# A change to a kernel

A Trainium2 kernel in Tile. Each change is traced through the code before it is run; then its result is given, and at the end why.

## The inputs

From the reference program:

~~~python
kernel_name = 'mk_gnn_preln_d1_gnn_r16_5f8bbf'
~~~

The reference program's inputs, by name, type and shape:

~~~text
x: float32 [6250, 256]
src: int32 [100000]
dst: int32 [100000]
L0_gnn_W1_self: float32 [256, 512]
L0_gnn_W1_neigh: float32 [256, 512]
L0_gnn_b1: float32 [512]
L0_gnn_W2_pool: float32 [512, 512]
L0_gnn_b2_pool: float32 [512]
L0_gnn_W2_self: float32 [512, 512]
L0_gnn_W2_neigh: float32 [512, 512]
L0_gnn_b2: float32 [512]
L0_gnn_W3_neigh: float32 [512, 512]
L0_gnn_b3: float32 [512]
L0_gnn_W4_self: float32 [512, 512]
L0_gnn_W4_neigh: float32 [512, 512]
L0_gnn_b4: float32 [512]
L0_gnn_W_fc: float32 [512, 256]
L0_gnn_b_fc: float32 [256]
~~~

## The kernel

This version passes the check below. Parts that the changes do not touch are left out, as marked.

~~~python
import math
from contextlib import ExitStack
import concourse.bass as bass
import concourse.tile as tile
from concourse import mybir
from concourse.masks import make_identity
from concourse._compat import with_exitstack
F32 = mybir.dt.float32
BF16 = mybir.dt.bfloat16
F16 = mybir.dt.float16
F8 = mybir.dt.float8e4
I32 = mybir.dt.int32
# ... lines 13 to 15 left out
PSUM = bass.MemoryType.PSUM
# ... lines 17 to 21 left out
BLOCKS = (52, 100, 220, 180, 130, 100)
# ... lines 23 to 64 left out
):
# ... lines 66 to 79 left out
    assert NT % LG == 0 and FO == FI and 2 * FO == FH and E % 16 == 0 and sum(BLOCKS) == T
# ... lines 81 to 92 left out
    for tb in BLOCKS:
        offs.append(offs[-1] + tb * P)
    NB = len(BLOCKS)
# ... lines 96 to 133 left out
    assert all(tb % 2 == 0 for tb in BLOCKS)
    kept = [tb // 2 + 1 for tb in BLOCKS]
# ... lines 136 to 144 left out
    with tc.tile_pool(name="pads", bufs=1) as pp:
# ... lines 146 to 159 left out
        for b, n in enumerate(kept):
# ... lines 161 to 180 left out
    LOOKS = ((0, 13), (13, 25), (25, 37), (37, NT))
# ... lines 182 to 188 left out
    at = 0
    for g0, g1 in g_of:
        m_at.append(at)
        at += g1 - g0 + 1
# ... lines 193 to 207 left out
    def product(wp, pst, psm, w, rhs, put):
        k_n = w.shape[1] // P
        for m in range(w.shape[0] // P):
# ... lines 211 to 217 left out
            pm = bank(psm, "pm", "pm_w", (rhs.shape[2],))
# ... lines 219 to 223 left out
    def bias_rows(psm, b, rhs, put, *more):
        pm = bank(psm, "pm", "pm_b", (rhs.shape[2],))
# ... lines 226 to 250 left out
    def merged(*lists):
        keyed = [((i + 1.0) / len(l), n, i, f) for n, l in enumerate(lists)
                 for i, f in enumerate(l)]
        return [f for _, _, _, f in sorted(keyed, key=lambda v: v[:3])]
# ... lines 255 to 289 left out
    def build_narrow(d, keys, pool, psb, copies):
# ... lines 291 to 293 left out
        for v in range(WT2):
# ... lines 295 to 308 left out
            def run(v=v):
# ... lines 310 to 326 left out
                def look(n):
                    s0, s1 = LOOKS[n]
                    at = NW1 + len(LOOKS) * (d - H1) + n
                    many = pool.tile([P, 13, P], BF16, name="many", bufs=1)
                    nc.scalar.activation(many[:, : s1 - s0, :], A[:, s0:s1, :], AF.Relu,
                                         bias=less, accum_out=most[:, at : at + 1])
# ... lines 333 to 342 left out
    class Hub:
# ... lines 344 to 359 left out
        def rest(self):
            at = set(self.hot_at[: self.hot])
            return [(None if i in at else w[0], w[1])
                    for i, w in enumerate(self.work) if i >= self.done]
# ... lines 364 to 372 left out
    def sums(pool, psg, table, F, srcT, keyT, jb, h, done, deep, hub, wait=0, counts=0, todo=None, rest=0,
# ... lines 374 to 380 left out
        before = hub.done
# ... lines 382 to 393 left out
        for g in range(g_of[h][0], NG):
            pg = bank(psg, "pg", "pg", (2 * F if wide else F + counts,))
            n = min(G, T - g * G)
            for k in range(n):
# ... lines 398 to 413 left out
                at = j - j0 + 1
                if at > wait:
                    hub.advance(before + math.ceil((len(hub.work) - before) * (at - wait)
# ... lines 417 to 419 left out
                for i, t in enumerate(list(pair)):
# ... lines 421 to 423 left out
                    if next(t[0], None) is None:
                        pair.remove(t)
                if aside and next(aside[0], None) is None:
# ... lines 427 to 441 left out
        while aside:
            for _ in aside.pop(0):
                pass
        for t in [t for t, _ in pair] + list(todo):
            for _ in t:
                pass
# ... lines 448 to 482 left out
    def kept_row(b, t, whole, half):
# ... lines 484 to 486 left out
        nc.vector.tensor_scalar(t, t, -(BLOCKS[b] / 2.0 - 1.0), None, op0=ALU.add)
        nc.vector.tensor_tensor(t, t, half, op=ALU.max)
    def segments():
# ... lines 490 to 492 left out
        for b, tb in enumerate(BLOCKS):
            t0 = offs[b] // P
            for flat, put in ((sflat, srcI), (dflat, dstI)):
                nc.sync.dma_start(
                    put[:, t0 : t0 + tb],
                    flat[offs[b] : offs[b + 1]].rearrange("(p t) -> p t", t=tb),
                )
        for _ in range(60):
# ... lines 501 to 504 left out
        for b, tb in enumerate(BLOCKS):
            t0 = offs[b] // P
            sl_ = slice(t0, t0 + tb)
            nc.vector.memset(same[:, t0 : t0 + 1], 0.0)
            nc.vector.tensor_copy(rows_df[:, b : b + 1], dstF[:, t0 : t0 + 1])
            nc.vector.tensor_copy(rows_dl[:, b : b + 1], dstF[:, t0 + tb - 1 : t0 + tb])
# ... lines 511 to 541 left out
    with ExitStack() as pro:
        pst = pro.enter_context(tc.tile_pool(name="pst0", bufs=3, space=PSUM))
        psm = pro.enter_context(tc.tile_pool(name="psm0", bufs=3, space=PSUM))
# ... lines 545 to 607 left out
        sel = [ep.tile([P, n], F32, name=f"sel{c}")
               for c, n in enumerate((RB1, *(NC - 1) * (RB * P - RB1,)))]
# ... lines 610 to 626 left out
        pc = bank(psm, "pm", "pc_c", (NC,))
# ... lines 628 to 655 left out
        def row_begins(b0, b1, cs):
            pa = bank(psm, "pm", "pa", (RB, 2))
# ... lines 658 to 665 left out
        def check_room():
            pr_ = bank(psm, "pm", "pr_s", (NC * P,))
# ... lines 668 to 734 left out
        def tail_keys():
# ... lines 736 to 740 left out
            pb = bank(psm, "pm", "pb_f", (nw,))
# ... lines 742 to 786 left out
        def products1():
            yield from product(ep, pst, psm, W1_self, w2p, Wa)
            yield from product(ep, pst, psm, W1_neigh, w2p, Wb)
            yield from bias_rows(psm, b1c, w2p, crow, b2p)
# ... lines 791 to 805 left out
        for g in range(len(groups)):
# ... lines 807 to 809 left out
            next(steps, None)
# ... lines 811 to 814 left out
        for _ in steps:
            pass
# ... lines 817 to 827 left out
    with ExitStack() as on:
        pst = on.enter_context(tc.tile_pool(name="pst1", bufs=1, space=PSUM))
        psm = on.enter_context(tc.tile_pool(name="psm1", bufs=1, space=PSUM))
        psg = on.enter_context(tc.tile_pool(name="psg1", bufs=2, space=PSUM))
        psd = on.enter_context(tc.tile_pool(name="psd1", bufs=2, space=PSUM))
        wk = on.enter_context(tc.tile_pool(name="fl1", bufs=2))
        def h0_row(s):
            return Z1[:, s, :]
        def done1(d, acc):
            r = rmean[:, d : d + 1]
            nc.vector.tensor_copy(deg[:, d : d + 1], acc[:, FI : FI + 1])
            nc.vector.tensor_scalar_max(r, acc[:, FI : FI + 1], 1.0)
            nc.vector.reciprocal(r, r)
            o = only[:, d : d + 1]
            nc.vector.tensor_scalar(o, acc[:, FI + 1 : FI + 2], float(P), None, op0=ALU.mult)
            nc.vector.tensor_add(o, o, acc[:, FI + 2 : FI + 3])
            m1 = wk.tile([P, FI], F32, name="m1")
            nc.scalar.activation(m1, acc[:, :FI], AF.Copy, scale=r)
            yield 1
            yield 1
            yield 1
            pt = bank(pst, "pt", "pt_m", (2 * KI, P))
            for k in range(KI):
                for part in range(3):
                    c = part * FI + k * P
                    nc.tensor.matmul(pt[:, k, :], Z1[:, d, c : c + P], ident_b,
                                     start=(part == 0), stop=(part == 2))
            for k in range(KI):
                nc.tensor.transpose(pt[:, KI + k, :], m1[:, k * P : (k + 1) * P], ident)
            th = wk.tile([P, 2 * KI, P], F32, name="th")
            nc.scalar.copy(th, pt)
            nc.sync.dma_start(tab_t[d].rearrange("p (k n) -> p k n", n=P), th)
            yield 1
            yield 1
            yield 1
            yield 1
            ph = bank(psm, "pm", "pm_hp")
            for k in range(KI):
                nc.tensor.matmul(ph, th[:, k, :], Wa[:, k, :], start=(k == 0), stop=False)
            yield 1
            for k in range(KI):
                nc.tensor.matmul(ph, th[:, KI + k, :], Wb[:, k, :], start=False,
                                 stop=(k == KI - 1))
            hp = wk.tile([P, FH], F32, name="hpf")
            nc.vector.tensor_add(hp, ph, crow)
            nc.scalar.activation(hp, hp, AF.Relu)
            nc.sync.dma_start(tab_p[d * P : (d + 1) * P, :], hp)
        todo = []
        As.append(wk.tile([P, NT, P], F8, name="A1", bufs=1))
        builds = [None] + [build(d, As[d % 2], (sk1, mk1, 0), bpool, psb1) for d in range(1, H1)]
        denses = [dense(range(NT), lambda s, A=As[d % 2]: A[:, s, :], h0_row, FI, psd,
                        lambda acc, d=d: todo.append(done1(d, acc)), extra=3)
                  for d in range(H1)]
        work = []
        for d in range(H1):
            work += merged(denses[d], builds[d + 1]) if d + 1 < H1 else denses[d]
        hub = Hub(made.rest() + work)
        sums(wk, psg, tab_h, FI, srcT, keyT, JC * P, H1, done1, 14, hub, counts=3, todo=todo, rest=24,
             aside=[segments()])
    layer1.close()
    def node_rows(pool, psm):
        def t(w=NT, dt=F32):
            return pool.tile([P, w], dt, name="nr%d" % next(names))
        names = iter(range(99))
        inc, exc, end, beg = t(), t(), t(), t()
        nc.vector.tensor_tensor_scan(inc, deg, deg, 0.0, op0=ALU.add, op1=ALU.max)
        nc.vector.tensor_sub(exc, inc, deg)
        diff = t(P)
        nc.gpsimd.iota(diff, pattern=[[1, P]], base=0, channel_multiplier=-1,
                       allow_small_or_imprecise_dtypes=True)
        nc.vector.tensor_scalar(diff, diff, 0.0, None, op0=ALU.is_gt)
        ones = t(P)
        nc.vector.memset(ones, 1.0)
        ps = bank(psm, "pm", "ps_n", (NT,))
        nc.tensor.matmul(ps, ones, exc, start=True, stop=False)
        nc.tensor.matmul(ps, diff, deg, start=False, stop=True)
        nc.vector.tensor_copy(beg, ps)
        nc.vector.tensor_add(end, beg, deg)
        d1, has = t(), t()
        nc.vector.tensor_scalar(d1, deg, 1.0, None, op0=ALU.add)
        nc.vector.reciprocal(rgcn, d1)
        nc.vector.tensor_scalar(has, deg, 0.0, None, op0=ALU.is_gt)
        yield
# ... lines 911 to 917 stand in the diff
            nc.vector.scalar_tensor_tensor(ok, q, 0.0, has, op0=ALU.is_ge, op1=ALU.mult)
            nc.vector.scalar_tensor_tensor(ok, beg, float(offs[b + 1]), ok, op0=ALU.is_lt,
                                           op1=ALU.mult)
            nc.vector.tensor_mul(q, q, ok)
            yield
            nc.vector.tensor_scalar(pI, q, 1.0 / tb, None, op0=ALU.mult)
            nc.vector.tensor_copy(pF, pI)
            nc.vector.scalar_tensor_tensor(t_, pF, -float(tb), q, op0=ALU.mult, op1=ALU.add)
            nc.vector.tensor_scalar(off, t_, 0.0, None, op0=ALU.is_lt)
            nc.vector.tensor_sub(pF, pF, off)
            nc.vector.scalar_tensor_tensor(t_, off, float(tb), t_, op0=ALU.mult, op1=ALU.add)
            yield
            nc.vector.tensor_scalar(off, t_, float(tb), None, op0=ALU.is_ge)
            nc.vector.tensor_add(pF, pF, off)
            nc.vector.scalar_tensor_tensor(t_, off, -float(tb), t_, op0=ALU.mult, op1=ALU.add)
            yield
            kept_row(b, t_, pI, off)
            nc.vector.scalar_tensor_tensor(t_, t_, float(P), pF, op0=ALU.mult, op1=ALU.add)
            yield
            nc.vector.scalar_tensor_tensor(off, pF, float(tb), beg, op0=ALU.mult,
                                           op1=ALU.subtract)
            nc.vector.tensor_scalar(off, off, -float(offs[b]), None, op0=ALU.is_ge)
            nc.vector.tensor_scalar(pF, pF, float(kept[b] * P + 1), None, op0=ALU.add)
            nc.vector.tensor_sub(pF, pF, t_)
            nc.vector.tensor_mul(pF, pF, off)
            nc.vector.tensor_add(t_, t_, pF)
            yield
            nc.vector.tensor_scalar(t_, t_, float(run_at[b]), None, op0=ALU.add)
            nc.vector.tensor_sub(off, only, t_)
            nc.vector.tensor_mul(off, off, lone)
            nc.vector.tensor_add(t_, t_, off)
            nc.vector.tensor_scalar(t_, t_, -z, None, op0=ALU.add)
            nc.vector.tensor_mul(t_, t_, ok)
            nc.vector.tensor_scalar(rows_of[b], t_, z, None, op0=ALU.add)
            yield
        for k in range(4):
            over = t()[:1, :]
            nc.vector.memset(over, 0.0)
            if k % 2:
                nc.vector.tensor_tensor(over[:, H1 : NT - 1], lim[:, k, H1 : NT - 1],
                                        beg[:1, H1 + 1 :], op=ALU.is_lt)
            else:
                nc.vector.tensor_tensor(over[:, H1:], lim[:, k, H1:], beg[:1, H1:], op=ALU.is_gt)
            nc.vector.tensor_reduce(bad[:1, 4 + k : 5 + k], over, AX.X, ALU.max)
    span3 = ctx.enter_context(tc.tile_pool(name="span3", bufs=1))
    jb = g_of[H3][0] * G
    srcE = span3.tile([P, T - jb], I32, name="srcE")
    nc.scalar.dma_start(srcE, stash_e[0, :, jb - JC * P : T - JC * P].bitcast(I32))
    keyE = span3.tile([P, T - jb], F32, name="keyE")
    nc.scalar.dma_start(keyE, stash_e[1, :, jb - JC * P : T - JC * P])
    acc3 = [span3.tile([P, FH], F32, name=f"acc3_{d}") for d in range(H3)]
    begun = set()
    def add3(d, v):
        if d in begun:
            nc.vector.tensor_add(acc3[d], acc3[d], v)
        else:
            begun.add(d)
            nc.scalar.copy(acc3[d], v)
    with tc.tile_pool(name="fl2c", bufs=1) as ck, ExitStack() as late:
        pst = psm = late.enter_context(tc.tile_pool(name="pst2", bufs=3, space=PSUM))
        one_tag[id(pst)] = "pw"
        psd = late.enter_context(tc.tile_pool(name="psd2", bufs=2, space=PSUM))
        psb = late.enter_context(tc.tile_pool(name="psb2", bufs=2, space=PSUM))
        psr = late.enter_context(tc.tile_pool(name="psr2", bufs=1, space=PSUM))
        usA = ck.tile([P, KI, FH], F32, name="usA")
        usB = ck.tile([P, KI, FH], F32, name="usB")
        un = ck.tile([P, KH, FH], F32, name="unf")
        skR = ck.tile([P, RB * P - RB1], F32, name="skR")
        mkR = ck.tile([P, RB * P - RB1], F32, name="mkR")
        nc.scalar.dma_start(skR, stash_k[:, 0, RB1:])
        nc.scalar.dma_start(mkR, stash_k[:, 1, RB1:])
        keepT = ck.tile([P, NB, P], F32, name="keepTf")
        contT = ck.tile([P, NB, P], F32, name="contTf")
        xmore = late.enter_context(tc.tile_pool(name="xrows2", bufs=3))
        def chains():
            for b in range(NB):
                rows = bank(pst, "pt", "rowsf", (2, P))
                for i, v in enumerate((rows_df, rows_dl)):
                    nc.tensor.transpose(rows[:, i, :], v[:, b : b + 1].to_broadcast([P, P]),
                                        ident)
# ... lines 998 to 1007 left out
        def products2(wp):
            wfc = load_w(wp, W_fc, KH, FO, "wfcf")
            b1c, b2c, b3c, b4c = (load_col(wp, b, f"col{i}")
                                  for i, b in enumerate((b1, b2, b3, b4)))
# ... lines 1012 to 1018 left out
            def prod(w, rhs, put):
                return product(wp, pst, psm, w, rhs, put)
# ... lines 1021 to 1027 left out
            yield from bias_rows(psm, b1c, us, b1r)
            yield from bias_rows(psm, b2c, V, b2r, b1r)
            yield from bias_rows(psm, b4c, wfc, b4r, bfc)
            yield from bias_rows(psm, b3c, B4, qrow, b2r)
            nc.vector.tensor_add(qrow[:, :FO], qrow[:, :FO], b4r)
        wk = late.enter_context(tc.tile_pool(name="fl2", bufs=2))
        top = late.enter_context(ExitStack())
        wpool = top.enter_context(tc.tile_pool(name="fw2", bufs=1))
        def carry(b, last):
# ... lines 1037 to 1057 left out
            for _ in range(4):
                yield
            pc = bank(psm, "pm", "pcf")
            for k in range(KH):
                nc.tensor.transpose(pc[:, k * P : (k + 1) * P], cT[:, k, :], ident)
            for _ in range(3):
# ... lines 1064 to 1066 left out
            for _ in range(4):
# ... lines 1068 to 1070 left out
            for b in range(b_of[d][0], b_of[d][1] + 1):
                t = wk.tile([P, FH], F32, name="tot", bufs=4)
                nc.gpsimd.indirect_dma_start(
                    out=t, out_offset=None, in_=rows2[0 : run_at[b] + n_of[b], :],
                    in_offset=bass.IndirectOffsetOnAxis(ap=rows_of[b][:, d : d + 1], axis=0),
                )
                tots.append(t)
            th = wk.tile([P, 2 * KI, P], F32, name="th2", bufs=4)
            nc.scalar.dma_start(th, tab_t[d].rearrange("p (k n) -> p k n", n=P))
            return tots, th
        def done2(d):
            tots, th = totals(d)
            for _ in range(6):
                yield
            hm = tots[0]
            for t in tots[1:]:
                nc.vector.tensor_tensor(hm, hm, t, op=ALU.max)
            yield
            pt = bank(pst, "pt", "pt_hTf", (KH, P))
            for j in range(KH):
                nc.tensor.transpose(pt[:, j, :], hm[:, j * P : (j + 1) * P], ident)
            yield
            hT = wk.tile([P, KH, P], F32, name="hTf")
            nc.scalar.copy(hT, pt)
            yield
            pm = bank(psm, "pm", "pm_prf")
            for k in range(KI):
                nc.tensor.matmul(pm, th[:, k, :], usA[:, k, :], start=(k == 0), stop=False)
            yield
            for k in range(KI):
                nc.tensor.matmul(pm, th[:, KI + k, :], usB[:, k, :], start=False, stop=False)
            yield
            for c in range(KH):
                nc.tensor.matmul(pm, hT[:, c, :], un[:, c, :], start=False, stop=(c == KH - 1))
                if c == 1:
                    yield
            yield
            yield
            yield
            r3 = early_pool[0].tile([P, 3 * FH], BF16, name="r3", bufs=2 * BATCH + 1)
            hi, mid, lo = (r3[:, i * FH : (i + 1) * FH] for i in range(3))
            nc.scalar.copy(hi, pm)
            yield
            nc.tensor.matmul(pm, minus_b, hi, start=False, stop=True, skip_group_check=True)
            yield
            nc.scalar.copy(mid, pm)
            yield
            nc.tensor.matmul(pm, minus_b, mid, start=False, stop=True, skip_group_check=True)
            yield
            nc.scalar.copy(lo, pm)
            nc.scalar.dma_start(tab_r[d * P : (d + 1) * P, :], r3)
            if EARLY[0] <= d < EARLY[1]:
                ready.append((d, r3))
                if len(ready) == BATCH or d == EARLY[0]:
                    early_products()
            yield
        BATCH = 4
        ready = []
        early = Hub()
        early_pool = []
        summed = []
        def take_sums():
            while summed:
                add3(*summed.pop(0))
        def early_products():
            batch = dict(ready)
            ss = sorted(batch)
            ready.clear()
            for d in range(H3):
                got = {}
                def load(d=d, got=got):
                    got[0] = early_pool[0].tile([P, BATCH, P], F8, name="ae", bufs=16)
                    nc.sync.dma_start(got[0][:, : len(ss), :].bitcast(BF16),
                                      tab_a[d, :, ss[0] : ss[-1] + 1, :])
                work = dense(ss, lambda s, got=got: got[0][:, s - ss[0], :],
                             lambda s: batch[s], FH, psd, lambda v, d=d: summed.append((d, v)),
                             own=d)
                def then(w):
                    take_sums()
                    w()
# ... lines 1151 to 1158 stand in the diff
            [w for d in ds for w in build_narrow(d, (skR, mkR, RB1), wk, psb, copies)]
            for ds in (range(H1, H3), range(H3, H4))
        )
        hub = Hub(first + rest, 12)
        def step(put, held, st, row):
            nc.vector.scalar_tensor_tensor(put, held, st, row, op0=ALU.mult, op1=ALU.max)
        def stored(b, r0, rows):
            n = rows.shape[1]
            nc.sync.dma_start(
                runs[b][r0 * P : (r0 + n) * P, :].rearrange("(g p) f -> p g f", p=P), rows)
        tiles, begun2, begun_at = [], 0, 0
        ends = []
        now = []
        at = 0
        for b in reversed(range(NB)):
            tb = BLOCKS[b]
            t0 = offs[b] // P
            run = psr.tile([P, FH], F32, name="run")
            for s0 in range(0, tb, G2):
                X = (xmore if at // G2 % 2 else xpool).tile([P, G2, FH], F32, name="X2")
                for k in range(G2):
                    t = t0 + s0 + k
                    nc.gpsimd.indirect_dma_start(
                        out=X[:, k, :], out_offset=None, in_=tab_p,
                        in_offset=bass.IndirectOffsetOnAxis(ap=srcI[:, t : t + 1], axis=0),
                    )
                    row, st = X[:, k, :], same[:, t : t + 1]
                    if s0 + G2 >= tb:
                        step(row, X[:, 0, :] if k else run, st, row)
                        if k:
                            stored(b, s0 // 2, X)
                    elif k == 0 and s0:
                        step(run, run, st, row)
                    elif k:
                        held = run if s0 else X[:, 0, :]
                        if s0 == 0:
                            step(run, held, st, row)
                        step(X[:, 0, :], row, st, held)
                        if s0:
                            step(run, run, st, row)
                        stored(b, s0 // 2, X[:, :1, :])
                    at += 1
                    if at > 8:
# ... lines 1202 to 1207 stand in the diff
                        top.close()
                        early_pool.append(
                            top.enter_context(tc.tile_pool(name="early3", bufs=1)))
                    if at <= EARLY_AT:
                        hub.advance(math.ceil(len(first) * max(0, at - 16) / (EARLY_AT - 16)))
                    else:
                        hub.advance(len(first) + math.ceil(
                            len(rest) * (at - EARLY_AT) / (T - 100 - EARLY_AT)))
                    early.advance(early.done + math.ceil(early.left() / 32))
                    if s0 + k > 2 and ends and next(ends[0], 0) == 0:
                        ends.pop(0)
                        tiles += [d for d in reversed(range(NT)) if b_of[d][0] == last_b]
                    if (tiles and not ends and at >= begun_at + 11
                            and begun2 < NT * (at - FIRST_AT) / (T - 20 - FIRST_AT)):
                        begun_at = at
                        now.append(done2(tiles.pop(0)))
                        begun2 += 1
                    for g in list(now):
                        if next(g, 0) == 0:
                            now.remove(g)
            end = carry(b, X[:, 1, :])
# ... lines 1229 to 1234 stand in the diff
        while tiles or now:
            if tiles and len(now) < 2:
                now.append(done2(tiles.pop(0)))
            for g in list(now):
                if next(g, 0) == 0:
                    now.remove(g)
        for f in copies:
            f()
        early.advance(len(early.work))
        take_sums()
        nc.vector.tensor_scalar(most[:, :NW1], most[:, :NW1], less, None, op0=ALU.add)
        nc.vector.tensor_reduce(bad[:, 3:4], most, AX.X, ALU.max)
        nc.vector.tensor_scalar(bad[:, 3:4], bad[:, 3:4], 0.0, None, op0=ALU.is_gt)
    upto2.close()
    def stream(pool, chunks):
        got = {}
        where = {(d, s): i for i, (d, s0, s1) in enumerate(chunks) for s in range(s0, s1)}
        def load(i):
            if i >= len(chunks):
                return
            d, s0, s1 = chunks[i]
            got[i] = pool.tile([P, 7, P], F8, name="ac", bufs=5)
            t = got[i][:, : s1 - s0, :]
            nc.scalar.dma_start(t.bitcast(BF16), tab_a[d, :, s0:s1, :])
        for i in range(4):
            load(i)
        def block(d, s):
            i = where[d, s]
            if s == chunks[i][1]:
                load(i + 4)
            return got[i][:, s - chunks[i][1], :]
        return block
    def resident(pool, table, F, s0, s1):
        zt = pool.tile([P, s1 - s0, 3 * F], BF16, name=f"zt{s0}", bufs=1)
        nc.sync.dma_start(zt, table[s0 * P : s1 * P, :].rearrange("(c p) f -> p c f", p=P))
        return {s: zt[:, s - s0, :] for s in range(s0, s1)}
    with ExitStack() as on:
        psd = on.enter_context(tc.tile_pool(name="psd3", bufs=2, space=PSUM))
        psg = on.enter_context(tc.tile_pool(name="psg3", bufs=3, space=PSUM))
        psm = on.enter_context(tc.tile_pool(name="psm3", bufs=2, space=PSUM))
        zk = on.enter_context(tc.tile_pool(name="fz4", bufs=1))
        Z4 = {}
        z4_kept = ((13, 20), (20, 27), (27, 34), (34, 41), (41, 45))
        z4_late = ((0, 7), (7, 13), (45, NT))
        for s0, s1 in z4_kept:
            zt = zk.tile([P, s1 - s0, 3 * FO], BF16, name=f"zt{s0}", bufs=1)
            Z4.update({s: zt[:, s - s0, :] for s in range(s0, s1)})
        with tc.tile_pool(name="fl3", bufs=2) as wk:
            def done3(d, acc):
                q = wk.tile([P, FH], F32, name="q", bufs=2)
                if d < H3:
                    nc.vector.tensor_add(q, acc, acc3[d])
                    nc.vector.scalar_tensor_tensor(q, q, rgcn[:, d : d + 1], qrow,
                                                   op0=ALU.mult, op1=ALU.add)
                else:
                    if d in Z3:
                        z = Z3[d]
                    else:
                        z = wk.tile([P, 3 * FH], BF16, name="zown", bufs=2)
                        nc.sync.dma_start(z, tab_r[d * P : (d + 1) * P, :])
                        yield 1
                        yield 1
                        yield 1
                    own = bank(psm, "pm", "pm_own")
                    for part in range(3):
                        nc.tensor.matmul(own, ident_b, z[:, part * FH : (part + 1) * FH],
                                         start=(part == 0), stop=(part == 2))
                    yield 1
                    nc.vector.tensor_add(acc, acc, own)
                    nc.vector.scalar_tensor_tensor(q, acc, rgcn[:, d : d + 1], qrow,
                                                   op0=ALU.mult, op1=ALU.add)
                q3 = Z4[d] if d in Z4 else wk.tile([P, 3 * FO], BF16, name="q3")
                parts(q[:, FO:], FO, q3)
                nc.sync.dma_start(tab_s[d * P : (d + 1) * P, :], q3)
                nc.sync.dma_start(xq[d * P : (d + 1) * P, :], q[:, :FO])
                yield 1
            late = ((EARLY[1], 44), (44, NT), (0, EARLY[0]))
            Z3 = {}
            for s0, s1 in late:
                Z3.update(resident(wk, tab_r, FH, s0, s1))
# ... lines 1315 to 1322 left out
        with tc.tile_pool(name="fl4", bufs=2) as wk:
# ... lines 1324 to 1380 left out
):
# ... lines 1382 to 1402 left out
    psm = ctx.enter_context(tc.tile_pool(name="psm", bufs=4, space=PSUM))
# ... lines 1404 to 1423 left out
    before = const.tile([P, P], F32, name="before")
    nc.vector.tensor_scalar(before, diff, 0.0, None, op0=ALU.is_gt)
# ... lines 1426 to 1438 left out
    with tc.tile_pool(name="edges", bufs=1) as ep:
# ... lines 1440 to 1469 left out
        with tc.tile_pool(name="sort", bufs=1) as sp:
# ... lines 1471 to 1537 left out
    with tc.tile_pool(name="cm", bufs=1) as cp:
# ... lines 1539 to 1583 left out
    with tc.tile_pool(name="ln", bufs=3) as lp:
# ... lines 1585 to 1645 left out
    def carry(last, run, F, op):
        with tc.tile_pool(name="carry", bufs=1) as cp:
# ... lines 1648 to 1652 left out
            pc = psm.tile([P, F], F32, tag="pm", name="pc")
# ... lines 1654 to 1696 left out
    def self_part():
        with tc.tile_pool(name="self", bufs=2) as sp:
            for i0 in range(0, NT, 4):
# ... lines 1700 to 1706 left out
                for c in range(KH):
                    pm = psm.tile([P, 4, P], F32, tag="pm", name="pm_self")
# ... lines 1709 to 1717 left out
    def weight_products():
        with tc.tile_pool(name="wt", bufs=1) as wp:
# ... lines 1720 to 1724 left out
            def product(w, rhs, put):
                for m in range(KH):
# ... lines 1727 to 1734 left out
                    pm = psm.tile([P, f], F32, tag="pm", name="pm_w")
# ... lines 1736 to 1745 left out
            pq = psm.tile([P, FH], F32, tag="pm", name="pq")
            bias_rows(pq, b3c, B4)
            nc.scalar.copy(qrow, pq)
            pb = psm.tile([P, FO], F32, tag="pm", name="pb")
# ... lines 1750 to 1755 left out
            pv = psm.tile([P, FH], F32, tag="pm", name="pv")
# ... lines 1757 to 1780 left out
    def node_rows():
        with tc.tile_pool(name="nr", bufs=1) as np_:
            c = np_.tile([P, NT], F32, name="c")
            nc.vector.tensor_copy(c, hist)
            inc = np_.tile([P, NT], F32, name="inc")
            nc.vector.tensor_tensor_scan(inc, c, c, 0.0, op0=ALU.add, op1=ALU.max)
            exc = np_.tile([P, NT], F32, name="exc")
            nc.vector.tensor_sub(exc, inc, c)
            ps = psh.tile([P, NT], F32, tag="ph", name="ps")
            nc.tensor.matmul(ps, ones, exc, start=True, stop=False)
            nc.tensor.matmul(ps, before, c, start=False, stop=True)
            last = np_.tile([P, NT], F32, name="last")
            nc.vector.scalar_tensor_tensor(last, c, -1.0, ps, op0=ALU.add, op1=ALU.add)
            bound = np_.tile([P, P - 1], F32, name="bound")
            nc.gpsimd.iota(bound, pattern=[[T, P - 1]], base=T, channel_multiplier=0,
                           allow_small_or_imprecise_dtypes=True)
            ge = np_.tile([P, NT, P - 1], BF16, name="ge")
            nc.vector.tensor_tensor(
                ge, bound[:, None, :].to_broadcast([P, NT, P - 1]),
                last[:, :, None].to_broadcast([P, NT, P - 1]), op=ALU.is_le,
            )
            pe = np_.tile([P, NT], F32, name="pe")
            nc.vector.tensor_reduce(pe, ge, AX.X, ALU.add)
            row = np_.tile([P, NT], F32, name="row")
            nc.vector.tensor_scalar(row, last, float(P), -float(ZROW), op0=ALU.mult, op1=ALU.add)
            nc.vector.scalar_tensor_tensor(
                row, pe, -float(P * T - 1), row, op0=ALU.mult, op1=ALU.add
            )
            has = np_.tile([P, NT], F32, name="has")
            nc.vector.tensor_scalar(has, c, 0.0, None, op0=ALU.is_gt)
            nc.vector.tensor_mul(row, row, has)
            nc.vector.tensor_scalar(S_end, row, float(ZROW), None, op0=ALU.add)
            d = np_.tile([P, NT], F32, name="d")
            nc.vector.tensor_scalar_max(d, c, 1.0)
            nc.vector.reciprocal(rmean, d)
            d1 = np_.tile([P, NT], F32, name="d1")
            nc.vector.tensor_scalar(d1, c, 1.0, None, op0=ALU.add)
            nc.vector.reciprocal(rgcn, d1)
# ... lines 1819 to 1825 left out
    node_rows()
    with tc.tile_pool(name="l1", bufs=2) as wk:
        for i in range(NT):
# ... lines 1829 to 1831 left out
            pm = psm.tile([P, KH, P], F32, tag="pm", name="pm_h1")
# ... lines 1833 to 1838 left out
            ph = psm.tile([P, FH], F32, tag="pm", name="pm_hp")
# ... lines 1840 to 1846 left out
    for i in range(NT):
        pm = psm.tile([P, FH], F32, tag="pm", name="pm_ps")
# ... lines 1849 to 1852 left out
    with tc.tile_pool(name="x2", bufs=6) as xp:
        aggregate(xp, tab_hp, run_h, FH, 2, ALU.max)
    with tc.tile_pool(name="l2", bufs=2) as wk:
        for i in range(NT):
            hm = total(wk, run_h, i, FH)
            hT = transposed(wk, hm, KH, "hT")
            pm = psm.tile([P, FH], F32, tag="pm", name="pm_pr")
# ... lines 1860 to 1864 left out
    with tc.tile_pool(name="x3", bufs=6) as xp:
        aggregate(xp, tab_pr, run_h, FH, 2, ALU.add)
    with tc.tile_pool(name="l3", bufs=3) as wk:
# ... lines 1868 to 1878 left out
    with tc.tile_pool(name="x4", bufs=6) as xp:
        aggregate(xp, tab_q, run_i, FO, 4, ALU.add)
    with tc.tile_pool(name="l4", bufs=3) as wk:
# ... lines 1882 to 1914 left out
~~~

## The check

Each version is built for the chip and then run in the instruction-level simulator with its race detector on. The run must end, and the outputs must be finite and agree with the reference within bounds. A version can fail by a data race, a semaphore race, a deadlock, NaN or inf, wrong values, a read of memory that it has not written, or a refusal by the build. The simulator fills memory that was never written with NaN and refuses most reads of bytes that still belong to an earlier tile. Tile gives a tile its slot at its first write; tiles of one tag take their slots in the order in which the code first writes them, while other ready work may be reordered; a deadlock over slots is found when the kernel is built. The race detector takes semaphore waits and drains, with what follows from them, as order. Queue order serves between TensorE's matmuls and transposes, except in the row-tile case below; on another engine it does not order a compute instruction's write after an earlier compute instruction's read, whatever the distance. It also counts as data races, when nothing orders them, two engines on one PSUM bank and 32-partition quadrant, reads included; two matmuls from different row tiles of one tiling mode into one bank and quadrant; and two Pool instructions in which different Q7 cores both read or both write the same 16 partitions, the cores being counted from each operand's start partition. A wait on an engine's compute instruction covers its earlier compute instructions. Most reads of SBUF or PSUM bytes last written under another tensor's name are refused, padding included.

## Change 1, to the kernel above

~~~diff
--- before.py
+++ after.py
@@ -911,7 +911,7 @@
         q, ok, pF, t_, off, lone = t(), t(), t(), t(), t(), t()
         nc.vector.tensor_scalar(lone, deg, 1.0, None, op0=ALU.is_equal)
         pI = t(NT, I32)
-        for b, tb in enumerate(BLOCKS):
+        for b, tb in reversed(list(enumerate(BLOCKS))):
             z = float(run_at[b] + kept[b] * P)
             nc.vector.tensor_scalar(q, end, float(offs[b + 1]), -1.0 - offs[b], op0=ALU.min,
                                     op1=ALU.add)
@@ -1151,8 +1151,9 @@
                 early.add([(load, work[0])] + [lambda w=w, i=i: then(w) if i == len(work) - 2 else w()
                                                for i, w in enumerate(work[1:])])
         todo = [chains()]
-        for _ in node_rows(wk, psm):
-            pass
+        finding = node_rows(wk, psm)
+        for _ in range(7):
+            next(finding)
         steps = products2(wpool)
         copies = []
         first, rest = (
@@ -1202,6 +1203,8 @@
                         next(steps, None)
                         if todo and next(todo[0], 0) == 0:
                             todo.pop(0)
+                    if at >= 130 and at % 12 == 0:
+                        next(finding, None)
                     if at == MADE_AT:
                         for _ in steps:
                             pass
@@ -1229,6 +1232,8 @@
             next(end)
             ends.append(end)
             last_b = b
+        for _ in finding:
+            pass
         for _ in end:
             pass
         tiles += [d for d in reversed(range(NT)) if b_of[d][0] == 0]
~~~

### Trace

1. The diff, in order.
   - Hunk 1: the block loop in `node_rows` runs b = 5 down to 0. It touches `q`, `ok`, `pF`, `t_`, `off`, `pI` and `rows_of[b]`.
   - Hunk 2: the generator is kept as `finding` and advanced seven times instead of being drained.
   - Hunk 3: inside the edge loop, `finding` advances when `at >= 130 and at % 12 == 0`.
   - Hunk 4: `finding` is drained after the block loop. No shape, pool, tag or PSUM bank is added.

2. How far do seven advances go? The first stops at the `yield` after `has`, before `lone`. Each block has six yields: after `nc.vector.tensor_mul(q, q, ok)`, after the first quotient fix, after the second, after `kept_row` and its `t_`, after `nc.vector.tensor_add(t_, t_, pF)`, and after the write of `rows_of[b]`. So 1 + 6 = 7, and the seventh stops just after `rows_of[5]` is written. The total is 1 + 36 = 37 yields, so no bare `next(finding)` meets StopIteration.

3. Does any block need a result of an earlier one? For each b, `q` is rewritten from `end`, then `ok` from `q` and `has`, `pI` and `pF` from `q`, and `t_` and `off` after them. `lone`, `has`, `beg`, `end` are set before the loop and only read inside it. `kept_row(b, t_, pI, off)` takes its operands as arguments; its first lines, 484 to 486, are left out, but the printed ones alter `t` by block b only. The reversed order gives the same values.

4. When are the other blocks written? T = 52 + 100 + 220 + 180 + 130 + 100 = 782. Advances fall at 132, 144, ..., 780, which is 55, and 31 are needed. Block 4 takes 132 to 192, block 3 ends at 264, block 2 at 336, block 1 at 408, block 0 at 480; the `over` part runs at 492. The final drain is empty.

5. Is `rows_of` read before it is written in the code? The printed reader is `totals`: `for b in range(b_of[d][0], b_of[d][1] + 1)`. Tiles enter by `b_of[d][0] == last_b`, so the lowest block they read is `last_b`, and the others are higher.
   - Edge block 5 covers at 1 to 100. Its tiles come during block 4, after 100, and need `rows_of[5]`, present from the start.
   - Edge block 4 covers 101 to 230. Its tiles come after 230 and need blocks 4 and 5; block 4 was finished at 192.
   - Edge block 3 ends at 410 against 264, block 2 at 630 against 336, block 1 at 730 against 408. Block 0's tiles come after 782 against 480.

   The descending order of hunk 1 is what makes this fit: in ascending order `rows_of[5]` would have come last. Here each write precedes its gather in the code, with at least 38 edge tiles to spare, so Tile sees a read after a write and waits.

6. Can a scratch tile lose its bytes while the generator is suspended? `t()` names each tile `"nr%d" % next(names)`, a name of its own, in `wk` with two buffers. `wk` belongs to `late`; the mid-loop `top.close()` frees `fw2`, opened afterwards. No other tile takes those names, so `q`, `t_`, `beg` and the rest hold.

7. Does the PSUM bank of `ps_n` stay open? It is taken, written by two matmuls, and read by `nc.vector.tensor_copy(beg, ps)` before the first yield. `chains()` is only created before that, not advanced, so its `pst` order is the same and no bank is held across a suspension.

8. Are inputs alive later? `deg` and `only` are written in `done1`, which is over. `lim` is allocated in left-out lines; it was read after `layer1.close()`, and the next printed close of an outer pool, `upto2.close()`, comes after the drain. `bad[:1, 4 + k : 5 + k]` is now written at 492, before the printed use of `bad[:, 3:4]` at the end, in other columns. Its final reader is left out.

9. Are the interleaved Vector instructions safe by their neighbours? They use the same operands and engine; `step` works on `X`, `run` and `same`, which are other tiles. Dependencies within the chain are per tile, and Tile emits their waits, so the stale same-engine read that the Trainium skill warns of is covered. No slot cycle appears, since no tag is reused.

10. Weighing: the riskiest new access is the gather through `rows_of[4]`, first possible after at = 230; its write at 192 closes it. No fault is met, and the forecast is a pass, with the left-out readers of `bad` and `rows_of` as the remaining doubt.

Verdict before the run: it passes the check (chance of passing: 90 in 100).

### Result

The version passed the check.

## Why change 1 passed

A near version read memory that it had not written, or went out of bounds:

~~~text
RuntimeError: Attempt to read data for sbuf tensor rows_of5_129 (id: 31) accessed memory that's uninitialized
~~~

From that version to this one:

~~~diff
--- before.py
+++ after.py
@@ -1153,5 +1153,5 @@
         todo = [chains()]
         finding = node_rows(wk, psm)
-        for _ in range(6):
+        for _ in range(7):
             next(finding)
         steps = products2(wpool)
~~~

It holds because seven `next(finding)` calls run before the edge loop. `node_rows` yields once after `has` and then six times per block, so 1 + 6 = 7 advances stop just after the write of `rows_of[5]`, the first block in the reversed order. From then on it advances only when `at >= 130 and at % 12 == 0`, which is first true at 132.

The near version has `range(6)`. It stops one yield earlier, after `nc.vector.tensor_add(t_, t_, pF)`, so `rows_of[5]` would be written only at 132. Block 5 covers at 1 to 100 and its tiles become ready during block 4. The message names `rows_of5_129`, read uninitialized; the reader is likely the gather in `totals`, which takes `rows_of[b][:, d : d + 1]`. `FIRST_AT` is not printed, so the exact tile count of that read is not shown. The read was issued in the code before the write, so Tile had no earlier write to wait for. That the read then meets uninitialized bytes is the message's rule; that code order decides it follows from the generator's code.

The other blocks have room: `rows_of[4]` is written at 192, with block 4 ending at 230; block 3 at 264 against 410; block 2 at 336 against 630; block 1 at 408 against 730; block 0 at 480 against 782.

On a chip. No chip run of this version is shown, and a pass in the simulator leaves that open.

The trace in hindsight. The forecast was right. Steps 2 and 5 decided it: 1 + 6 = 7 advances, `rows_of[5]` "present from the start", and the later writes at 192, 264, 336, 408 and 480 all recount correctly. Step 10 misranks: "the riskiest new access is the gather through `rows_of[4]`". With one advance fewer, `rows_of[4]` would come at 204, still before 230, while `rows_of[5]` would come at 132, and the near run read it unwritten. The result settles the doubt over the left-out readers of `bad` and `rows_of` for this simulator check. Step 3 rested partly on the left-out head of `kept_row`, and step 8 on the left-out allocation of `lim` and final reader of `bad`.

To carry over. When a drained generator is spread over a loop, count its yields up to each result's write and compare that with the loop count at which the first reader is issued, for the first result as well as the later ones.
